# A change to a kernel

A Trainium2 kernel in raw Bass. Each change is traced through the code before it is run; then its result is given, and at the end why.

## The inputs

The reference program's inputs, by name, type and shape:

~~~text
x: float32 [64, 256, 256]
ctx_768: float32 [64, 77, 192]
L0_xattn_Wq: float32 [256, 512]
L0_xattn_Wk: float32 [192, 512]
L0_xattn_Wv: float32 [192, 512]
L0_xattn_Wo: float32 [512, 256]
L0_xattn_bo: float32 [256]
L0_ffn_sim_matrix: float32 [256, 16]
L0_ffn_gates: float32 [16]
L0_ffn_q_proj: float32 [16, 256, 64]
L0_ffn_k_proj: float32 [16, 256, 64]
L0_ffn_v_proj: float32 [16, 256, 64]
L0_ffn_o_proj: float32 [16, 64, 256]
~~~

## The kernel

This version passes the check below. Parts that the changes do not touch are left out, as marked.

~~~python
import concourse.bass as bass
from concourse import mybir
from concourse.alu_op_type import AluOpType as ALU
from contextlib import ExitStack
F32 = mybir.dt.float32
F32R = mybir.dt.float32r
U32 = mybir.dt.uint32
ACT = mybir.ActivationFunctionType
AX = mybir.AxisListType
def xattn_moe_kernel(nc, x, ctx_in, Wq, Wk, Wv, Wo, bo, sim_matrix, gates, q_proj, k_proj, v_proj, o_proj, out):
    B, T, C = x.shape
    NC, DC = ctx_in.shape[1:]
    P = 128
    NT = T // P
    CC = C // P
    INNER = Wq.shape[1]
    D = 64
# ... lines 18 to 24 stand in the diff
    DK = DC // 2
    RG = 32
    EPS = 1e-5
    TINY = 1e-12
# ... lines 29 to 40 stand in the diff
    def a_at(n, fill):
        return A_FILLS * n + fill + 1
    def b_at(n, fill):
# ... lines 44 to 55 stand in the diff
        return per_batch * n + which + 1
    def known(n):
        return isinstance(n, int)
# ... lines 59 to 61 left out
    with es:
        def sb(name, shape, dt=F32):
            return es.enter_context(nc.sbuf_tensor(name, shape, dt))
        def split(name, shape):
            return sb(name + "_hi", shape, F32R), sb(name + "_lo", shape, F32R)
        def sem(name):
            return es.enter_context(nc.semaphore(name))
        wq = split("wq", [P, CC, INNER])
        wk = split("wk", [DK, 2, INNER])
        wv = split("wv", [DK, 2, INNER])
        wo = split("wo", [P, HC, C])
        wqkv = split("wqkv", [P, CC, E, QKV])
        wo2 = split("wo2", [P, EP, C])
        wsim = split("wsim", [P, CC, E])
        bo_all = sb("bo_all", [P, C])
        sig = sb("sig", [P, E])
# ... lines 78 to 87 stand in the diff
        x2a = sb("x2a", [P, NT, C])
        x2b = sb("x2b", [P, NT, C])
        x2n = sb("x2n", [P, NT, C])
# ... lines 91 to 94 left out
        rn = sb("rn", [P, 3, NT])
        ct = sb("ct", [NC, DC])
# ... lines 97 to 110 stand in the diff
        z = sb("z", [P, NT, E])
        top = sb("top", [P, NT, 8])
# ... lines 113 to 120 left out
        w = sb("w", [P, NT, E])
        w_sum = sb("w_sum", [P, 2, NT])
        rw = sb("rw", [P, NT, E])
        rw_c = sb("rw_c", [P, NT, 2 * RG])
# ... lines 125 to 136 stand in the diff
        y = mix[:, EP - NT:EP, :]
        banks_a = [es.enter_context(nc.psum_tensor(f"bank_a{k}", [P, 512], F32)) for k in range(A_BANKS)]
        banks_b = [es.enter_context(nc.psum_tensor(f"bank_b{k}", [P, 512], F32)) for k in range(B_BANKS)]
        banks_c = [es.enter_context(nc.psum_tensor(f"bank_c{k}", [P, 512], F32)) for k in range(C_BANKS)]
        def bank_a(fill):
            return banks_a[fill % A_BANKS]
        def bank_b(fill):
            return banks_b[fill % B_BANKS]
        def bank_c(fill):
            return banks_c[fill % C_BANKS]
        a_fill, a_hi, a_evac = sem("a_fill"), sem("a_hi"), sem("a_evac")
        b_fill, b_hi, b_evac = sem("b_fill"), sem("b_hi"), sem("b_evac")
        c_fill, c_hi, c_evac = sem("c_fill"), sem("c_hi"), sem("c_evac")
        x_in, ct_in, y_out = sem("x_in"), sem("ct_in"), sem("y_out")
        ln_stats = [sem(f"ln_stats{k}") for k in (1, 2)]
        ln_var = [sem(f"ln_var{k}") for k in (1, 2)]
# ... lines 153 to 165 stand in the diff
        pad_done = sem("pad_done")
        passed = sem("passed")
# ... lines 168 to 173 stand in the diff
        SP_COLS = EP * T // 2
        stage = [mix[:, k * EP // 2:(k + 1) * EP // 2, :].rearrange("p a b -> p (a b)") for k in range(2)]
        E4 = E // 4
# ... lines 177 to 182 left out
        def chunked_piece(dst, src, n):
            rows, cols = src.shape[0], src.shape[2]
# ... lines 185 to 240 left out
        def _(pe):
            def product(dst, lhs, rhs, start=True, stop=True):
                nc.tensor.matmul(dst, lhs[1], rhs[0], start=start, stop=False)
                nc.tensor.matmul(dst, lhs[0], rhs[1], start=False, stop=False)
                return nc.tensor.matmul(dst, lhs[0], rhs[0], start=False, stop=stop)
# ... lines 246 to 253 stand in the diff
                        pe.wait_ge(b_evac, b_read(n, fill - B_BANKS))
                    else:
                        pe.wait_ge(b_evac, b_read(n - 1, fill - B_BANKS + B_FILLS))
            def ring_c(n, fill):
                if not (known(n) and n == 0 and fill < C_BANKS):
                    if fill >= C_BANKS:
                        pe.wait_ge(c_evac, c_read(n, fill - C_BANKS))
                    else:
                        pe.wait_ge(c_evac, c_read(n - 1, fill - C_BANKS + C_FILLS))
# ... lines 263 to 265 left out
            def a_xT(n):
                ring_a(n, A_XT)
                pe.wait_ge(ln_done[0], at(NT, n, NT - 1))
                for cc in range(CC):
                    for t in range(NT):
                        last = nc.tensor.transpose(bank_a(A_XT)[:, cc * T + t * P:cc * T + (t + 1) * P],
                                                   xn[:, t, cc * P:(cc + 1) * P], ident[:, :])
                last.then_inc(a_fill, 1)
            def a_cT(n):
                ring_a(n, A_CT)
                pe.wait_ge(ct_in, 16 * (n + 1))
                for k in range(2):
                    last = nc.tensor.transpose(bank_a(A_CT)[0:DK, k * P:k * P + NC], ct[:, k * DK:(k + 1) * DK],
                                               ident[0:NC, 0:NC])
                last.then_inc(a_fill, 1)
            def a_q(n, j):
# ... lines 282 to 288 stand in the diff
                        last = product(bank_a(fill)[:, k * T:(k + 1) * T],
                                       part(wq, slice(None), cc, slice(hc * P, (hc + 1) * P)),
                                       part(xT, slice(None), cc, slice(None)), cc == 0, cc == CC - 1)
                last.then_inc(a_fill, 1)
# ... lines 293 to 357 stand in the diff
                ring_b(n, B_XT)
                pe.wait_ge(ln_done[1], at(NT, n, NT - 1))
                for cc in range(CC):
                    for t in range(NT):
                        last = nc.tensor.transpose(bank_b(B_XT)[:, cc * T + t * P:cc * T + (t + 1) * P],
                                                   x2n[:, t, cc * P:(cc + 1) * P], ident[:, :])
                last.then_inc(b_fill, 1)
            def b_route(n):
# ... lines 366 to 393 left out
            def c_s(n):
                ring_c(n, C_S)
                pe.wait_ge(c_evac, c_read(n, C_QK))
                for t in range(NT):
                    keys = (t + 1) * P
                    last = product(bank_c(C_S)[:, t * P:t * P + keys], part(qkT, slice(None), 0, slice(t * P, (t + 1) * P)),
                                   part(qkT, slice(None), 1, slice(0, keys)))
                last.then_inc(c_fill, 1)
            def c_pT(n):
                ring_c(n, C_PT)
                pe.wait_ge(p2_ready, at(NT, n, NT - 1))
# ... lines 405 to 434 stand in the diff
                last.then_inc(c_fill, 1)
            def c_y(n):
                ring_c(n, C_Y)
                weights(n, W_O2)
                for t in range(NT):
                    for ep in range(EP):
                        if t == 0 and ep % 2 == 0:
                            pe.wait_ge(mix_lo, at(4, n, ep // 2))
                        last = product(bank_c(C_Y)[:, t * C:(t + 1) * C],
# ... lines 444 to 453 left out
            def step(i):
                h, a, b, c = i + 1, i, i - 1, i - 2
                def do_a(fn, *k):
                    if on(a):
                        fn(a, *k)
                def do_b(*js):
                    for j in js:
                        if on(b):
                            b_qkv(b, j)
# ... lines 463 to 487 stand in the diff
                do_b(3)
# ... lines 489 to 510 stand in the diff
                do_b(13)
                if on(h):
# ... lines 513 to 523 left out
        def _(act):
# ... lines 525 to 530 left out
            def a_part(n, fill, dst, src):
                act.wait_ge(a_fill, a_at(n, fill))
                nc.scalar.activation(dst, src, copy).then_inc(a_hi, 1)
            def a_xT(n):
                a_part(n, A_XT, xT[0][:, :, :].rearrange("p a b -> p (a b)"), bank_a(A_XT)[:, :])
            def a_cT(n):
                if known(n) and n == 0:
                    act.wait_ge(pad_done, 2)
                src = bank_a(A_CT)[0:DK, 0:2 * P].rearrange("p (a b) -> p a b", a=2)
                a_part(n, A_CT, cT[0][:, :, 0:NC], src[:, :, 0:NC])
# ... lines 541 to 560 stand in the diff
            def b_exp(n):
                act.wait_ge(g_ready, at(1, n, 0))
                nc.scalar.activation(w[:, :, :], g[:, :, :], ACT.Exp).then_inc(e_ready, 1)
            def c_part(n, fill, dst, src):
                act.wait_ge(c_fill, c_at(n, fill))
                nc.scalar.activation(dst, src, copy).then_inc(c_hi, 1)
            def c_qk(n):
                c_part(n, C_QK, qkT[0][:, :, :].rearrange("p a b -> p (a b)"), bank_c(C_QK)[0:D, :])
            def c_exp(n):
                for t in range(NT):
# ... lines 571 to 583 stand in the diff
            def step(i):
                h, a, b, c = i + 1, i, i - 1, i - 2
# ... lines 586 to 614 stand in the diff
            for i in range(-1, 3):
                step(i)
# ... lines 617 to 621 left out
        def _(dve):
            V = nc.vector
            V.memset(expo[:, 0:NT], -0.5).then_inc(consts, 1)
# ... lines 625 to 634 stand in the diff
            V.tensor_copy(sim_n[:, :], bank_b(B_ROUTE)[:, 0:E]).then_inc(sim_norm, 1)
            dve.wait_ge(sim_norm, 3)
            V.tensor_scalar(sim_n[:, :], sim_n[:, :], TINY, None, ALU.max).then_inc(sim_norm, 1)
            dve.wait_ge(sim_norm, 4)
            V.reciprocal(sim_n[:, :], sim_n[:, :]).then_inc(sim_step, 1)
# ... lines 640 to 668 left out
            def ln_b(k, n, src, dst):
                dve.wait_ge(ln_pow[k], at(1, n, 0))
                for t in range(NT):
                    V.tensor_scalar(dst[:, t, :], src[:, t, :], mv[k][:, t, 0:1], pow_out[k][:, 0, t:t + 1],
                                    ALU.subtract, ALU.mult).then_inc(ln_done[k], 1)
            def ln1_a(n):
                dve.wait_ge(x_in, 16 * (n + 1))
                ln_a(0, n, xt)
            def ln1_b(n):
                if not (known(n) and n == 0):
# ... lines 679 to 685 stand in the diff
                    dve.wait_ge(b_fill, b_at(n - 1, B_XT))
                ln_b(1, n, x2a, x2n)
                V.tensor_tensor(rn[:, 0, :], pow_out[1][:, 0, :], pow_out[1][:, 1, :], ALU.mult).then_inc(rn_step, 1)
# ... lines 689 to 692 left out
            def a_part(n, fill, pair, src):
                dve.wait_ge(a_hi, a_hi_at(n, fill))
                V.tensor_tensor(pair[1], src, pair[0].bitcast(F32), ALU.subtract).then_inc(a_evac, 1)
            def flat(pair, *at_):
                return [t[at_].rearrange("p a b -> p (a b)") for t in pair]
            def a_xT(n):
                a_part(n, A_XT, flat(xT, slice(None), slice(None), slice(None)), bank_a(A_XT)[:, :])
            def a_cT(n):
                src = bank_a(A_CT)[0:DK, 0:2 * P].rearrange("p (a b) -> p a b", a=2)
# ... lines 702 to 729 stand in the diff
                if not (known(n) and n == 0):
                    dve.wait_ge(x2_moved, at(1, n - 1, 0))
                V.tensor_tensor(x2a[:, :, :].rearrange("p a b -> p (a b)"), bank_a(A_Y)[:, :],
                                xb[:, :, :].rearrange("p a b -> p (a b)"), ALU.add).then_inc(a_evac, 1)
# ... lines 734 to 737 left out
            def b_route(n):
# ... lines 739 to 777 left out
            def c_part(n, fill, which, pair, src):
                dve.wait_ge(c_hi, at(3, n, which))
                V.tensor_tensor(pair[1], src, pair[0].bitcast(F32), ALU.subtract).then_inc(c_evac, 1)
            def c_qk(n):
                c_part(n, C_QK, 0, flat(qkT, slice(None), slice(None), slice(None)), bank_c(C_QK)[0:D, :])
            def c_s(n):
                dve.wait_ge(c_fill, c_at(n, C_S))
                apart(dve)
                for t in range(NT):
                    keys = slice(t * P, t * P + (t + 1) * P)
                    V.tensor_tensor_reduce(out=p2[:, keys], in0=bank_c(C_S)[:, keys], in1=causal[:, T - (t + 1) * P:T],
# ... lines 789 to 812 stand in the diff
                                aT2[:, :].unsqueeze(1).to_broadcast([P, 2, T]), ALU.mult).then_inc(c_evac, 1)
            def c_y(n):
                dve.wait_ge(c_fill, c_at(n, C_Y))
                dve.wait_ge(x2_moved, at(1, n, 0))
                V.tensor_tensor(y[:, :, :].rearrange("p a b -> p (a b)"), bank_c(C_Y)[:, :],
                                x2b[:, :, :].rearrange("p a b -> p (a b)"), ALU.add).then_inc(c_evac, 1)
            def step(i):
                h, a, b, c = i + 1, i, i - 1, i - 2
# ... lines 821 to 877 stand in the diff
            for i in range(-1, 3):
# ... lines 879 to 884 left out
        def _(pool):
            G = nc.gpsimd
# ... lines 887 to 911 left out
            def ln_pow_step(k, n):
                pool.wait_ge(ln_var[k], at(k + 1, n, k))
                m = (k + 1) * NT
                src = pow_in[k][:, :, :].rearrange("p a b -> p (a b)")[:, 0:m]
                dst = pow_out[k][:, :, :].rearrange("p a b -> p (a b)")[:, 0:m]
# ... lines 917 to 920 left out
                G.tensor_tensor(dst, src, expo[:, 0:m], ALU.pow).then_inc(ln_pow[k], 1)
            def a_xb(n):
                pool.wait_ge(x_in, 16 * (n + 1))
# ... lines 924 to 934 stand in the diff
                G.tensor_copy(x2b[:, :, :], x2a[:, :, :]).then_inc(x2_moved, 1)
            def b_route(n):
                pool.wait_ge(idx_ready, at(3, n, 2))
                apart(pool)
                G.tensor_scalar(z_top[:, :], top[:, :, 0], 0.0, None, ALU.max).then_inc(pool_step, 1)
                G.tensor_scalar(idle[:, :], top[:, :, 0], 0.0, None, ALU.is_le).then_inc(pool_step, 1)
# ... lines 941 to 957 left out
            def b_rw(n):
                pool.wait_ge(w_sum_ready, at(2, n, 1))
                if not (known(n) and n == 0):
                    pool.wait_ge(rw_c_ready, at(2, n - 1, 1))
                G.tensor_tensor(rw[:, :, :], w[:, :, :], w_sum[:, 1, :].unsqueeze(2).to_broadcast([P, NT, E]),
                                ALU.mult).then_inc(rw_ready, 1)
# ... lines 964 to 970 stand in the diff
            def b_sum(n, t):
                pool.wait_ge(b_evac, b_read(n, B_QKV + (t + 1) * EP - 1))
                if not (known(n) and n == 0):
                    pool.wait_ge(v2_ready, at(2, n - 1, 1))
                    pool.wait_ge(c_fill, c_at(n - 1, C_QK))
                G.tensor_tensor(qkv[:, t, :], acc[:, t, 0, :], acc[:, t, 1, :], ALU.add).then_inc(qkv_ready, 1)
            def c_v(n):
                pool.wait_ge(qkv_ready, at(NT, n, NT - 1))
# ... lines 979 to 987 stand in the diff
                                mixs[0].bitcast(F32)[:, 2 * j:2 * j + 2, :], ALU.subtract).then_inc(mix_lo, 1)
            def step(i):
                h, a, b, c = i + 1, i, i - 1, i - 2
                def do(n, fn, *k):
                    if on(n):
                        fn(n, *k)
# ... lines 994 to 1001 stand in the diff
                do(b, b_sum, 0)
# ... lines 1003 to 1031 left out
~~~

## The check

Each version is built for the chip and then run in the instruction-level simulator with its race detector on. The run must end, and the outputs must be finite and agree with the reference within bounds. A version can fail by a data race, a semaphore race, a deadlock, NaN or inf, wrong values, a read of memory that it has not written, or a refusal by the build. The simulator fills memory that was never written with NaN and refuses most reads of bytes that still belong to an earlier tile. The race detector takes semaphore waits and drains, with what follows from them, as order. Queue order serves between TensorE's matmuls and transposes, except in the row-tile case below; on another engine it does not order a compute instruction's write after an earlier compute instruction's read, whatever the distance. It also counts as data races, when nothing orders them, two engines on one PSUM bank and 32-partition quadrant, reads included; two matmuls from different row tiles of one tiling mode into one bank and quadrant; and two Pool instructions in which different Q7 cores both read or both write the same 16 partitions, the cores being counted from each operand's start partition. A wait on an engine's compute instruction covers its earlier compute instructions. Most reads of SBUF or PSUM bytes last written under another tensor's name are refused, padding included.

## Change 1, to the kernel above

~~~diff
--- before.py
+++ after.py
@@ -18,7 +18,6 @@
     H = INNER // D
     HC = INNER // P
     NCE = NC + NC % 2
-    DV = D + 2
     E = sim_matrix.shape[1]
     QKV = 3 * D
     EP = E // 2
@@ -29,12 +28,12 @@
     SCALE = D ** -0.5
     MASKED = -1e30
     BIG = 3e38
-    A_XT, A_CT, A_Q, A_K, A_V, A_S, A_AT, A_Y = 0, 1, 2, 4, 5, 6, 18, 20
-    A_PT, A_PV = (10, 11, 14, 15), (12, 13, 16, 17)
-    A_FILLS, A_BANKS = 21, 3
+    A_XT, A_CT, A_Q, A_K, A_V, A_KT, A_S, A_Y = 0, 1, 2, 4, 5, 6, 7, 17
+    A_PT, A_PV = (11, 12, 14, 15), (13, 16)
+    A_FILLS, A_BANKS = 18, 3
     B_XT, B_ROUTE, B_QKV = 0, 1, 2
     B_FILLS, B_BANKS = B_QKV + NT * EP, 3
-    C_QK, C_S, C_PT, C_PV, C_AT, C_RW, C_Y = 0, 1, 2, 3, 4, 5, 9
+    C_QK, C_S, C_RT, C_PT, C_PV, C_RW, C_Y = 0, 1, 2, 3, 4, 5, 9
     C_FILLS, C_BANKS = 10, 2
     assert A_FILLS % A_BANKS == 0 and B_FILLS % B_BANKS == 0 and C_FILLS % C_BANKS == 0
     HB = H // 2
@@ -44,12 +43,15 @@
         return B_FILLS * n + fill + 1
     def c_at(n, fill):
         return C_FILLS * n + fill + 1
+    def a_read(n, fill):
+        assert fill % A_FILLS != A_K
+        return (A_FILLS - 1) * n + fill + (1 if fill < A_K else 0)
     def b_read(n, fill):
         return (B_QKV + 2 * NT * EP) * n + (fill + 1 if fill < B_QKV else 2 * fill)
     def c_read(n, fill):
         return (C_FILLS + 1) * n + fill + (1 if fill < C_S else 2)
-    A_HI = {A_XT: 0, A_CT: 1, A_Q: 2, A_Q + 1: 3, A_K: 4, A_V: 5, A_PT[0]: 6, A_PT[1]: 7, A_PT[2]: 8,
-            A_PT[3]: 9, A_AT: 10, A_AT + 1: 11}
+    A_HI = {fill: k for k, fill in enumerate((A_XT, A_CT, A_Q, A_Q + 1, A_V, A_KT, A_PT[0], A_PT[1], A_PV[0],
+                                              A_PT[2], A_PT[3], A_PV[1]))}
     def a_hi_at(n, fill):
         return len(A_HI) * n + A_HI[fill] + 1
     def at(per_batch, n, which):
@@ -78,10 +80,7 @@
         ident = sb("ident", [P, P])
         causal = sb("causal", [P, T])
         expo = sb("expo", [P, 2 * NT])
-        iota_i = sb("iota_i", [P, E], mybir.dt.int32)
         iota = sb("iota", [P, E])
-        sim_n = sb("sim_n", [P, E])
-        half_e = sb("half_e", [P, E])
         xt = sb("xt", [P, NT, C])
         xb = sb("xb", [P, NT, C])
         xn = sb("xn", [P, NT, C])
@@ -97,14 +96,13 @@
         xT = split("xT", [P, CC, T])
         cT = split("cT", [DK, 2, NCE])
         qT = split("qT", [P, HC, T])
-        kT = split("kT", [P, HC, NCE])
-        v = split("v", [NC, H, DV])
+        kT = split("kT", [P, HC, 2, NCE])
+        v = split("v", [NC, HC, 3, D])
         s_max = sb("s_max", [P, 2 * NT, HB])
         probs = sb("probs", [P, NT, H, NC])
-        pT = split("pT", [NC, H, P])
-        r_sum = sb("r_sum", [P, 2 * NT, HB])
-        attn = sb("attn", [P, NT, HC, 2, D])
-        aT = split("aT", [P, NT, HC, P])
+        pT = split("pT", [NC, HB, T])
+        p_sum = sb("p_sum", [P, 2, 2, NT, HB])
+        aT = split("aT", [P, HC, T])
         x2T = split("x2T", [P, CC, T])
         rwT = sb("rwT", [2 * RG, T], F32R)
         sel = sb("sel", [2 * RG, EP, P], F32R)
@@ -125,12 +123,11 @@
         acc = sb("acc", [P, NT, 2, QKV])
         qkv = sb("qkv", [P, NT, QKV])
         qkT = split("qkT", [D, 2, T])
-        v2 = split("v2", [P, NT, D])
+        v2 = split("v2", [P, NT, 2, D])
         m2 = sb("m2", [P, NT])
         p2 = sb("p2", [P, P + T])
         p2_sum = sb("p2_sum", [P, 2, NT])
         p2T = split("p2T", [P, 3, P])
-        attn2 = sb("attn2", [P, NT, 2, D])
         aT2 = sb("aT2", [P, T])
         mix = sb("mix", [P, EP, T])
         mixs = split("mixs", [P, EP, T])
@@ -153,13 +150,14 @@
         ln_pow = [sem(f"ln_pow{k}") for k in (1, 2)]
         ln_done = [sem(f"ln_done{k}") for k in (1, 2)]
         rn_step = sem("rn_step")
+        k_ready = sem("k_ready")
         xb_ready, x2_moved = sem("xb_ready"), sem("x2_moved")
-        s_max_ready, p_ready, r_sum_ready = sem("s_max_ready"), sem("p_ready"), sem("r_sum_ready")
+        s_max_ready, p_exp, p_sum_ready, p_ready = sem("s_max_ready"), sem("p_exp"), sem("p_sum_ready"), sem("p_ready")
         top_ready, idx_ready = sem("top_ready"), sem("idx_ready")
         pool_step = sem("pool_step")
         g_ready, e_ready, w_ready, w_sum_ready = sem("g_ready"), sem("e_ready"), sem("w_ready"), sem("w_sum_ready")
         rw_ready, rw_c_ready, qkv_ready, v2_ready = sem("rw_ready"), sem("rw_c_ready"), sem("qkv_ready"), sem("v2_ready")
-        p2_ready, r2_ready, aT2_ready = sem("p2_ready"), sem("r2_ready"), sem("aT2_ready")
+        p2_exp, p2_sum_ready, p2_ready = sem("p2_exp"), sem("p2_sum_ready"), sem("p2_ready")
         mix_hi, mix_lo = sem("mix_hi"), sem("mix_lo")
         consts, wt_in, wt_hi, wt_ready = sem("consts"), [sem("wt_in0"), sem("wt_in1")], sem("wt_hi"), sem("wt_ready")
         small_in, sig_step, sim_step, sim_norm = sem("small_in"), sem("sig_step"), sem("sim_step"), sem("sim_norm")
@@ -168,6 +166,9 @@
         setup = acc[:, :, :, :].rearrange("p a b c -> p (a b c)")
         ones = setup[:, 0:P]
         sim_raw, sim_sq = [setup[:, P + k * CC * E:P + (k + 1) * CC * E].rearrange("p (a b) -> p a b", a=CC) for k in range(2)]
+        sim_n, half_e, iota_i = [setup[:, P + (2 * CC + k) * E:P + (2 * CC + k + 1) * E] for k in range(3)]
+        iota_i = iota_i.bitcast(mybir.dt.int32)
+        k_rows = probs[:, :, :, :].rearrange("p a b c -> p (a b c)")[0:NC, 0:INNER]
         sel_raw = probs[:, :, :, :].rearrange("p a b c -> p (a b c)")[0:2 * RG, 0:EP * P]
         def apart(eng):
             eng.sem_inc(passed, 1)
@@ -246,8 +247,12 @@
             def part(pair, *at_):
                 return [t[at_] for t in pair]
             def ring_a(n, fill):
-                if not (known(n) and n == 0 and fill < A_BANKS):
-                    pe.wait_ge(a_evac, a_at(n, fill - A_BANKS))
+                if fill - A_BANKS == A_K:
+                    pe.wait_ge(k_ready, at(1, n, 0))
+                elif fill >= A_BANKS:
+                    pe.wait_ge(a_evac, a_read(n, fill - A_BANKS))
+                elif not (known(n) and n == 0):
+                    pe.wait_ge(a_evac, a_read(n - 1, fill - A_BANKS + A_FILLS))
             def ring_b(n, fill):
                 if not (known(n) and n == 0 and fill < B_BANKS):
                     if fill >= B_BANKS:
@@ -282,7 +287,7 @@
                 fill = A_Q + j
                 ring_a(n, fill)
                 weights(n, W_Q)
-                pe.wait_ge(a_evac, a_at(n, A_XT))
+                pe.wait_ge(a_evac, a_read(n, A_XT))
                 for k in range(2):
                     hc = 2 * j + k
                     for cc in range(CC):
@@ -293,65 +298,62 @@
             def a_k(n):
                 ring_a(n, A_K)
                 weights(n, W_K)
-                pe.wait_ge(a_evac, a_at(n, A_CT))
-                for hc in range(HC):
-                    dst = bank_a(A_K)[:, hc * NCE:(hc + 1) * NCE]
-                    hs = slice(hc * P, (hc + 1) * P)
-                    for k in range(2):
-                        last = product(dst, part(wk, slice(None), k, hs), part(cT, slice(None), k, slice(None)), k == 0, k == 1)
+                pe.wait_ge(a_evac, a_read(n, A_CT))
+                for k in range(2):
+                    last = product(bank_a(A_K)[0:NC, :], part(cT, slice(None), k, slice(0, NC)),
+                                   part(wk, slice(None), k, slice(None)), k == 0, k == 1)
                 last.then_inc(a_fill, 1)
             def a_v(n):
                 ring_a(n, A_V)
                 weights(n, W_V)
-                dst = bank_a(A_V)[0:NC, :]
-                for k in range(2):
-                    last = product(dst, part(cT, slice(None), k, slice(0, NC)), part(wv, slice(None), k, slice(None)),
-                                   k == 0, k == 1)
+                for k in range(2):
+                    last = product(bank_a(A_V)[0:NC, :], part(cT, slice(None), k, slice(0, NC)),
+                                   part(wv, slice(None), k, slice(None)), k == 0, k == 1)
+                last.then_inc(a_fill, 1)
+            def a_kT(n):
+                ring_a(n, A_KT)
+                pe.wait_ge(k_ready, at(1, n, 0))
+                for hc in range(HC):
+                    last = nc.tensor.transpose(bank_a(A_KT)[:, hc * NCE:hc * NCE + NC], k_rows[:, hc * P:(hc + 1) * P],
+                                               ident[0:NC, 0:NC])
                 last.then_inc(a_fill, 1)
             def a_s(n, j):
-                fill, t = A_S + j, j // 2
+                fill, half, t = A_S + j, j // 2, j % 2
                 ring_a(n, fill)
-                pe.wait_ge(a_evac, a_at(n, A_K))
-                for k in range(HB):
-                    h = 2 * k + j % 2
-                    rows = slice((h % 2) * D, (h % 2 + 1) * D)
-                    last = product(bank_a(fill)[:, k * NCE:(k + 1) * NCE],
-                                   part(qT, rows, h // 2, slice(t * P, (t + 1) * P)), part(kT, rows, h // 2, slice(None)))
+                if known(n) and n == 0:
+                    pe.wait_ge(pad_done, 4)
+                pe.wait_ge(a_evac, a_read(n, A_KT))
+                for k in range(2):
+                    hc = 2 * half + k
+                    last = product(bank_a(fill)[:, k * 2 * NCE:(k + 1) * 2 * NCE],
+                                   part(qT, slice(None), hc, slice(t * P, (t + 1) * P)),
+                                   [w_[:, hc, :, :].rearrange("p a b -> p (a b)") for w_ in kT])
                 last.then_inc(a_fill, 1)
             def a_pT(n, j):
-                fill, t = A_PT[j], j // 2
+                fill, half, t = A_PT[j], j // 2, j % 2
                 ring_a(n, fill)
-                pe.wait_ge(p_ready, at(2 * NT, n, j))
+                pe.wait_ge(p_ready, at(2, n, half))
                 for k in range(HB):
-                    last = nc.tensor.transpose(bank_a(fill)[0:NC, k * P:(k + 1) * P],
-                                               probs[:, t, (j % 2) * HB + k, :], ident[:, :])
+                    last = nc.tensor.transpose(bank_a(fill)[0:NC, k * P:(k + 1) * P], probs[:, t, half * HB + k, :], ident[:, :])
                 last.then_inc(a_fill, 1)
-            def a_pv(n, j):
-                fill, t = A_PV[j], j // 2
+            def a_pv(n, half):
+                fill = A_PV[half]
                 ring_a(n, fill)
-                if known(n) and n == 0:
-                    pe.wait_ge(pad_done, 3)
-                pe.wait_ge(a_evac, a_at(n, A_PT[j]))
-                for k in range(HB):
-                    h = 2 * k + j % 2
-                    last = product(bank_a(fill)[:, k * DV:(k + 1) * DV],
-                                   part(pT, slice(None), (j % 2) * HB + k, slice(None)), part(v, slice(None), h, slice(None)))
-                last.then_inc(a_fill, 1)
-            def a_aT(n, t):
-                fill = A_AT + t
-                ring_a(n, fill)
-                pe.wait_ge(a_evac, a_at(n, A_PV[2 * t + 1]))
-                for hc in range(HC):
-                    last = nc.tensor.transpose(bank_a(fill)[:, hc * P:(hc + 1) * P],
-                                               attn[:, t, hc, :, :].rearrange("p a b -> p (a b)"), ident[:, :])
+                pe.wait_ge(a_evac, a_read(n, A_PT[2 * half + 1]))
+                for k in range(2):
+                    hc = 2 * half + k
+                    for odd in range(2):
+                        last = product(bank_a(fill)[:, k * T:(k + 1) * T],
+                                       [w_[:, hc, odd:odd + 2, :].rearrange("p a b -> p (a b)") for w_ in v],
+                                       part(pT, slice(None), 2 * k + odd, slice(None)), odd == 0, odd == 1)
                 last.then_inc(a_fill, 1)
             def a_y(n):
                 ring_a(n, A_Y)
                 weights(n, W_O)
-                pe.wait_ge(a_evac, a_at(n, A_AT + 1))
+                pe.wait_ge(a_evac, a_read(n, A_PV[1]))
                 for t in range(NT):
                     for hc in range(HC):
-                        last = product(bank_a(A_Y)[:, t * C:(t + 1) * C], part(aT, slice(None), t, hc, slice(None)),
+                        last = product(bank_a(A_Y)[:, t * C:(t + 1) * C], part(aT, slice(None), hc, slice(t * P, (t + 1) * P)),
                                        part(wo, slice(None), hc, slice(None)), hc == 0, hc == HC - 1)
                 last.then_inc(a_fill, 1)
             def b_xT(n):
@@ -405,30 +407,24 @@
                 for k in range(3):
                     last = nc.tensor.transpose(bank_c(C_PT)[:, k * P:(k + 1) * P], p2[:, k * P:(k + 1) * P], ident[:, :])
                 last.then_inc(c_fill, 1)
+            def c_rT(n):
+                ring_c(n, C_RT)
+                pe.wait_ge(rw_c_ready, at(2, n, 1))
+                apart(pe)
+                for t in range(NT):
+                    last = nc.tensor.transpose(bank_c(C_RT)[0:2 * RG, t * P:(t + 1) * P], rw_c[:, t, :], ident[:, :])
+                last.then_inc(c_fill, 1)
             def c_pv(n):
                 ring_c(n, C_PV)
                 pe.wait_ge(c_evac, c_read(n, C_PT))
                 pe.wait_ge(v2_ready, at(2, n, 1))
-                product(bank_c(C_PV)[:, 0:D], part(p2T, slice(None), 0, slice(None)), part(v2, slice(None), 0, slice(None)))
-                product(bank_c(C_PV)[:, D:2 * D], part(p2T, slice(None), 1, slice(None)),
-                        part(v2, slice(None), 0, slice(None)), True, False)
-                product(bank_c(C_PV)[:, D:2 * D], part(p2T, slice(None), 2, slice(None)),
-                        part(v2, slice(None), 1, slice(None)), False, True).then_inc(c_fill, 1)
-            def c_aT(n):
-                ring_c(n, C_AT)
-                pe.wait_ge(rw_c_ready, at(2, n, 1))
-                apart(pe)
-                for t in range(NT):
-                    nc.tensor.transpose(bank_c(C_AT)[0:2 * RG, T + t * P:T + (t + 1) * P], rw_c[:, t, :], ident[:, :])
-                pe.wait_ge(c_evac, c_read(n, C_PV))
-                for t in range(NT):
-                    last = nc.tensor.transpose(bank_c(C_AT)[:, t * P:(t + 1) * P],
-                                               attn2[:, t, :, :].rearrange("p a b -> p (a b)"), ident[:, :])
-                last.then_inc(c_fill, 1)
+                vs = [[w_[:, t, :, :].rearrange("p a b -> p (a b)") for w_ in v2] for t in range(NT)]
+                product(bank_c(C_PV)[:, 0:T], vs[0], [w_[:, 0:2, :].rearrange("p a b -> p (a b)") for w_ in p2T], True, False)
+                product(bank_c(C_PV)[:, P:T], vs[1], part(p2T, slice(None), 2, slice(None)), False, True).then_inc(c_fill, 1)
             def c_rw(n, j):
                 fill = C_RW + j
                 ring_c(n, fill)
-                pe.wait_ge(c_evac, c_read(n, C_AT))
+                pe.wait_ge(c_evac, c_read(n, C_RT))
                 for k in range(2):
                     last = nc.tensor.matmul(bank_c(fill)[:, k * T:(k + 1) * T], sel[:, 2 * j + k, :], rwT[:, :],
                                             start=True, stop=True)
@@ -463,25 +459,26 @@
                 def do_c(fn, *k):
                     if on(c):
                         fn(c, *k)
+                do_a(a_q, 0)
                 do_c(c_qk)
-                do_a(a_q, 0)
-                do_c(c_s)
+                do_a(a_q, 1)
                 if on(b):
                     b_route(b)
-                do_a(a_q, 1)
+                do_c(c_s)
                 do_a(a_k)
+                do_a(a_v)
+                do_c(c_rT)
+                do_a(a_kT)
                 do_c(c_pT)
-                do_a(a_v)
-                do_c(c_pv)
                 do_a(a_s, 0)
                 do_a(a_s, 1)
-                do_c(c_aT)
+                do_c(c_pv)
                 do_b(0)
+                do_a(a_s, 2)
                 do_c(c_rw, 0)
-                do_a(a_s, 2)
                 do_b(1)
+                do_a(a_s, 3)
                 do_c(c_rw, 1)
-                do_a(a_s, 3)
                 do_b(2)
                 do_c(c_rw, 2)
                 do_a(a_pT, 0)
@@ -489,22 +486,17 @@
                 do_c(c_rw, 3)
                 do_a(a_pT, 1)
                 do_b(4)
+                do_a(a_pv, 0)
                 do_b(5)
-                do_a(a_pv, 0)
-                do_a(a_pv, 1)
                 do_a(a_pT, 2)
                 do_b(6)
                 do_a(a_pT, 3)
                 do_b(7)
                 do_c(c_y)
-                do_a(a_pv, 2)
-                do_a(a_pv, 3)
-                do_b(8)
-                do_a(a_aT, 0)
-                do_b(9)
-                do_a(a_aT, 1)
+                do_a(a_pv, 1)
+                do_b(8, 9)
+                do_a(a_y)
                 do_b(10, 11)
-                do_a(a_y)
                 do_b(12)
                 if on(h):
                     a_xT(h)
@@ -541,20 +533,29 @@
             def a_q(n, j):
                 a_part(n, A_Q + j, qT[0][:, 2 * j:2 * j + 2, :].rearrange("p a b -> p (a b)"), bank_a(A_Q + j)[:, :])
             def a_k(n):
-                a_part(n, A_K, kT[0][:, :, :].rearrange("p a b -> p (a b)"), bank_a(A_K)[:, 0:HC * NCE])
+                act.wait_ge(a_fill, a_at(n, A_K))
+                nc.scalar.activation(k_rows, bank_a(A_K)[0:NC, :], copy).then_inc(k_ready, 1)
             def a_v(n):
                 if known(n) and n == 0:
-                    act.wait_ge(pad_done, 3)
-                a_part(n, A_V, v[0][:, :, 0:D], bank_a(A_V)[0:NC, :].rearrange("p (a b) -> p a b", a=H))
+                    act.wait_ge(pad_done, 4)
+                a_part(n, A_V, v[0][:, :, 0:3:2, :], bank_a(A_V)[0:NC, :].rearrange("p (a b c) -> p a b c", a=HC, b=2))
+            def a_kT(n):
+                act.wait_ge(a_fill, a_at(n, A_KT))
+                for k in range(2):
+                    rows = slice(k * D, (k + 1) * D)
+                    src = bank_a(A_KT)[rows, 0:HC * NCE].rearrange("p (a b) -> p a b", a=HC)[:, :, 0:NC]
+                    last = nc.scalar.activation(kT[0][rows, :, k, 0:NC], src, copy)
+                last.then_inc(a_hi, 1)
             def a_exp(n, j):
-                act.wait_ge(a_evac, a_at(n, A_S + j))
-                hs = slice((j % 2) * HB, (j % 2 + 1) * HB)
-                nc.scalar.activation(probs[:, j // 2, hs, :], probs[:, j // 2, hs, :], ACT.Exp,
-                                     scale=SCALE).then_inc(p_ready, 1)
+                half, t = j // 2, j % 2
+                act.wait_ge(a_evac, a_read(n, A_S + j))
+                nc.scalar.activation(probs[:, t, half * HB:(half + 1) * HB, :], probs[:, t, half * HB:(half + 1) * HB, :],
+                                     ACT.Exp, scale=SCALE).then_inc(p_exp, 1)
             def a_pT(n, j):
-                a_part(n, A_PT[j], pT[0][:, (j % 2) * HB:(j % 2 + 1) * HB, :].rearrange("p a b -> p (a b)"), bank_a(A_PT[j])[0:NC, :])
-            def a_aT(n, t):
-                a_part(n, A_AT + t, aT[0][:, t, :, :].rearrange("p a b -> p (a b)"), bank_a(A_AT + t)[:, :])
+                t = j % 2
+                a_part(n, A_PT[j], pT[0][:, :, t * P:(t + 1) * P], bank_a(A_PT[j])[0:NC, :].rearrange("p (a b) -> p a b", a=HB))
+            def a_pv(n, half):
+                a_part(n, A_PV[half], aT[0][:, 2 * half:2 * half + 2, :].rearrange("p a b -> p (a b)"), bank_a(A_PV[half])[:, :])
             def b_xT(n):
                 act.wait_ge(b_fill, b_at(n, B_XT))
                 nc.scalar.activation(x2T[0][:, :, :].rearrange("p a b -> p (a b)"), bank_b(B_XT)[:, :], copy).then_inc(b_hi, 1)
@@ -571,13 +572,14 @@
                     keys = slice(t * P, t * P + (t + 1) * P)
                     act.wait_ge(c_evac, c_read(n, C_S) - NT + 1 + t)
                     nc.scalar.activation(p2[:, keys], p2[:, keys], ACT.Exp, bias=m2[:, t:t + 1], scale=-1.0,
-                                         accum_out=p2_sum[:, 0, t:t + 1]).then_inc(p2_ready, 1)
+                                         accum_out=p2_sum[:, 0, t:t + 1]).then_inc(p2_exp, 1)
             def c_pT(n):
                 c_part(n, C_PT, p2T[0][:, :, :].rearrange("p a b -> p (a b)"), bank_c(C_PT)[:, 0:3 * P])
-            def c_aT(n):
-                act.wait_ge(c_fill, c_at(n, C_AT))
-                nc.scalar.activation(aT2[:, :], bank_c(C_AT)[:, 0:T], copy).then_inc(aT2_ready, 1)
-                nc.scalar.activation(rwT[:, :], bank_c(C_AT)[0:2 * RG, T:2 * T], copy).then_inc(c_hi, 1)
+            def c_rT(n):
+                c_part(n, C_RT, rwT[:, :], bank_c(C_RT)[0:2 * RG, 0:T])
+            def c_pv(n):
+                act.wait_ge(c_fill, c_at(n, C_PV))
+                nc.scalar.activation(aT2[:, :], bank_c(C_PV)[:, 0:T], copy).then_inc(c_evac, 1)
             def c_mix(n, j):
                 act.wait_ge(c_evac, c_read(n, C_RW + j))
                 nc.scalar.activation(mixs[0][:, 2 * j:2 * j + 2, :], mix[:, 2 * j:2 * j + 2, :], copy).then_inc(mix_hi, 1)
@@ -586,29 +588,31 @@
                 def do(n, fn, *k):
                     if on(n):
                         fn(n, *k)
+                do(a, a_q, 0)
                 do(c, c_qk)
-                do(a, a_q, 0)
+                do(a, a_q, 1)
                 do(c, c_exp)
-                do(a, a_q, 1)
                 do(b, b_exp)
                 do(a, a_k)
+                do(a, a_v)
+                do(c, c_rT)
+                do(a, a_kT)
                 do(c, c_pT)
-                do(a, a_v)
                 do(a, a_exp, 0)
                 do(a, a_exp, 1)
-                do(c, c_aT)
+                do(c, c_pv)
+                do(a, a_exp, 2)
                 do(c, c_mix, 0)
-                do(a, a_exp, 2)
+                do(a, a_exp, 3)
                 do(c, c_mix, 1)
-                do(a, a_exp, 3)
                 do(a, a_pT, 0)
                 do(c, c_mix, 2)
                 do(a, a_pT, 1)
                 do(c, c_mix, 3)
+                do(a, a_pv, 0)
                 do(a, a_pT, 2)
                 do(a, a_pT, 3)
-                do(a, a_aT, 0)
-                do(a, a_aT, 1)
+                do(a, a_pv, 1)
                 do(h, a_xT)
                 do(h, a_cT)
                 do(a, b_xT)
@@ -625,10 +629,10 @@
             V.memset(expo[:, NT:2 * NT], 0.5).then_inc(consts, 1)
             V.memset(ones[:, :], 1.0).then_inc(consts, 1)
             for k in range(2):
-                V.memset(cT[k].bitcast(F32)[:, :, NC:NCE], 0.0)
-                V.memset(v[k].bitcast(F32)[:, :, D:DV], 0.0).then_inc(pad_done, 1)
-            dve.wait_ge(pad_done, 2)
-            V.memset(v[0].bitcast(F32)[:, :, D:D + 1], 1.0).then_inc(pad_done, 1)
+                V.memset(cT[k].bitcast(F32)[:, :, NC:NCE], 0.0).then_inc(pad_done, 1)
+            for k in range(2):
+                V.memset(v[k].bitcast(F32)[:, :, :, :], 0.0)
+                V.memset(kT[k].bitcast(F32)[:, :, :, :], 0.0).then_inc(pad_done, 1)
             dve.wait_ge(small_in, 48)
             V.tensor_tensor(sim_sq[:, :, :], sim_raw[:, :, :], sim_raw[:, :, :], ALU.mult).then_inc(sim_step, 1)
             dve.wait_ge(sim_norm, 1)
@@ -679,7 +683,7 @@
                     dve.wait_ge(a_fill, a_at(n - 1, A_XT))
                 ln_b(0, n, xt, xn)
             def ln2_a(n):
-                dve.wait_ge(a_evac, a_at(n, A_Y))
+                dve.wait_ge(a_evac, a_read(n, A_Y))
                 ln_a(1, n, x2a)
             def ln2_b(n):
                 if not (known(n) and n == 0):
@@ -702,28 +706,36 @@
                 a_part(n, A_CT, [t[:, :, 0:NC] for t in cT], src[:, :, 0:NC])
             def a_q(n, j):
                 a_part(n, A_Q + j, flat(qT, slice(None), slice(2 * j, 2 * j + 2), slice(None)), bank_a(A_Q + j)[:, :])
-            def a_k(n):
-                a_part(n, A_K, flat(kT, slice(None), slice(None), slice(None)), bank_a(A_K)[:, 0:HC * NCE])
             def a_v(n):
-                a_part(n, A_V, [t[:, :, 0:D] for t in v], bank_a(A_V)[0:NC, :].rearrange("p (a b) -> p a b", a=H))
+                a_part(n, A_V, [w_[:, :, 0:3:2, :] for w_ in v],
+                       bank_a(A_V)[0:NC, :].rearrange("p (a b c) -> p a b c", a=HC, b=2))
+            def a_kT(n):
+                dve.wait_ge(a_hi, a_hi_at(n, A_KT))
+                for k in range(2):
+                    rows = slice(k * D, (k + 1) * D)
+                    src = bank_a(A_KT)[rows, 0:HC * NCE].rearrange("p (a b) -> p a b", a=HC)[:, :, 0:NC]
+                    last = V.tensor_tensor(kT[1][rows, :, k, 0:NC], src, kT[0].bitcast(F32)[rows, :, k, 0:NC], ALU.subtract)
+                last.then_inc(a_evac, 1)
             def a_s(n, j):
+                half, t = j // 2, j % 2
                 src = bank_a(A_S + j)[:, 0:HB * NCE].rearrange("p (a b) -> p a b", a=HB)[:, :, 0:NC]
                 dve.wait_ge(a_fill, a_at(n, A_S + j))
                 V.tensor_reduce(s_max[:, j, :], src, AX.X, ALU.max).then_inc(s_max_ready, 1)
                 dve.wait_ge(s_max_ready, at(2 * NT, n, j))
-                V.tensor_tensor(probs[:, j // 2, (j % 2) * HB:(j % 2 + 1) * HB, :], src,
+                V.tensor_tensor(probs[:, t, half * HB:(half + 1) * HB, :], src,
                                 s_max[:, j, :].unsqueeze(2).to_broadcast([P, HB, NC]), ALU.subtract).then_inc(a_evac, 1)
+            def a_psum(n, half):
+                dve.wait_ge(p_exp, at(2 * NT, n, 2 * half + 1))
+                V.tensor_reduce(p_sum[:, half, 0, :, :], probs[:, :, half * HB:(half + 1) * HB, :], AX.X,
+                                ALU.add).then_inc(p_sum_ready, 1)
+                dve.wait_ge(p_sum_ready, at(4, n, 2 * half))
+                V.reciprocal(p_sum[:, half, 1, :, :], p_sum[:, half, 0, :, :]).then_inc(p_sum_ready, 1)
             def a_pT(n, j):
-                a_part(n, A_PT[j], flat(pT, slice(None), slice((j % 2) * HB, (j % 2 + 1) * HB), slice(None)), bank_a(A_PT[j])[0:NC, :])
-            def a_pv(n, j):
-                src = bank_a(A_PV[j])[:, 0:HB * DV].rearrange("p (a b) -> p a b", a=HB)
-                dve.wait_ge(a_fill, a_at(n, A_PV[j]))
-                V.reciprocal(r_sum[:, j, :], src[:, :, D]).then_inc(r_sum_ready, 1)
-                dve.wait_ge(r_sum_ready, at(2 * NT, n, j))
-                V.tensor_tensor(attn[:, j // 2, :, j % 2, :], src[:, :, 0:D],
-                                r_sum[:, j, :].unsqueeze(2).to_broadcast([P, HB, D]), ALU.mult).then_inc(a_evac, 1)
-            def a_aT(n, t):
-                a_part(n, A_AT + t, flat(aT, slice(None), t, slice(None), slice(None)), bank_a(A_AT + t)[:, :])
+                t = j % 2
+                a_part(n, A_PT[j], [w_[:, :, t * P:(t + 1) * P] for w_ in pT],
+                       bank_a(A_PT[j])[0:NC, :].rearrange("p (a b) -> p a b", a=HB))
+            def a_pv(n, half):
+                a_part(n, A_PV[half], flat(aT, slice(None), slice(2 * half, 2 * half + 2), slice(None)), bank_a(A_PV[half])[:, :])
             def a_y(n):
                 dve.wait_ge(a_fill, a_at(n, A_Y))
                 dve.wait_ge(xb_ready, at(1, n, 0))
@@ -789,24 +801,22 @@
                                            scale=-SCALE, scalar=BIG, op0=ALU.add, op1=ALU.min,
                                            accum_out=m2[:, t:t + 1]).then_inc(c_evac, 1)
             def c_pT(n):
-                c_part(n, C_PT, 1, flat(p2T, slice(None), slice(None), slice(None)), bank_c(C_PT)[:, 0:3 * P])
-            def c_pv(n):
-                dve.wait_ge(p2_ready, at(NT, n, NT - 1))
-                V.reciprocal(p2_sum[:, 1, :], p2_sum[:, 0, :]).then_inc(r2_ready, 1)
-                dve.wait_ge(c_fill, c_at(n, C_PV))
-                dve.wait_ge(r2_ready, at(2, n, 0))
-                V.tensor_scalar(attn2[:, 0, :, :], bank_c(C_PV)[:, 0:D].unsqueeze(1).to_broadcast([P, 2, D]),
-                                p2_sum[:, 1, 0:1], None, ALU.mult).then_inc(r2_ready, 1)
-                V.tensor_scalar(attn2[:, 1, :, :], bank_c(C_PV)[:, D:2 * D].unsqueeze(1).to_broadcast([P, 2, D]),
-                                p2_sum[:, 1, 1:2], None, ALU.mult).then_inc(c_evac, 1)
-            def c_aT(n):
+                c_part(n, C_PT, 2, flat(p2T, slice(None), slice(None), slice(None)), bank_c(C_PT)[:, 0:3 * P])
+            def c_p(n):
+                dve.wait_ge(p2_exp, at(NT, n, NT - 1))
+                V.reciprocal(p2_sum[:, 1, :], p2_sum[:, 0, :]).then_inc(p2_sum_ready, 1)
+                dve.wait_ge(p2_sum_ready, at(1, n, 0))
+                for t in range(NT):
+                    keys = slice(t * P, t * P + (t + 1) * P)
+                    V.tensor_scalar(p2[:, keys], p2[:, keys], p2_sum[:, 1, t:t + 1], None, ALU.mult).then_inc(p2_ready, 1)
+            def c_rT(n):
                 rows = slice(RG, 2 * RG)
-                dve.wait_ge(c_hi, at(3, n, 2))
-                V.tensor_tensor(rwT[rows, :], bank_c(C_AT)[rows, T:2 * T], rwT.bitcast(F32)[rows, :],
+                dve.wait_ge(c_hi, at(3, n, 1))
+                V.tensor_tensor(rwT[rows, :], bank_c(C_RT)[rows, 0:T], rwT.bitcast(F32)[rows, :],
                                 ALU.subtract).then_inc(c_evac, 1)
             def c_mix(n, j):
                 dve.wait_ge(c_fill, c_at(n, C_RW + j))
-                dve.wait_ge(aT2_ready, at(1, n, 0))
+                dve.wait_ge(c_evac, c_read(n, C_PV))
                 if j == 3 and not (known(n) and n == 0):
                     dve.wait_ge(y_out, 16 * n)
                 V.tensor_tensor(mix[:, 2 * j:2 * j + 2, :], bank_c(C_RW + j)[:, :].rearrange("p (a b) -> p a b", a=2),
@@ -821,57 +831,55 @@
                 def do(n, fn, *k):
                     if on(n):
                         fn(n, *k)
+                do(a, a_q, 0)
                 do(c, c_qk)
-                do(a, a_q, 0)
+                do(a, a_q, 1)
+                do(b, b_route)
                 do(c, c_s)
-                do(b, b_route)
-                do(a, a_q, 1)
-                do(a, a_k)
+                do(a, a_v)
+                do(c, c_rT)
+                do(c, c_p)
+                do(b, b_wsum)
+                do(a, a_kT)
                 do(c, c_pT)
-                do(b, b_wsum)
-                do(a, a_v)
-                do(c, c_pv)
                 do(a, a_s, 0)
                 do(a, a_s, 1)
-                do(c, c_aT)
                 do(b, b_qkv, 0)
+                do(a, a_psum, 0)
+                do(a, a_s, 2)
                 do(c, c_mix, 0)
-                do(a, a_s, 2)
                 do(b, b_qkv, 1)
+                do(a, a_s, 3)
                 do(c, c_mix, 1)
-                do(a, a_s, 3)
                 do(b, b_qkv, 2)
+                do(a, a_psum, 1)
+                do(c, c_mix, 2)
                 do(a, a_pT, 0)
-                do(c, c_mix, 2)
                 do(b, b_qkv, 3)
+                do(c, c_mix, 3)
                 do(a, a_pT, 1)
-                do(c, c_mix, 3)
                 do(b, b_qkv, 4)
+                do(a, a_pv, 0)
                 do(b, b_qkv, 5)
-                do(a, a_pv, 0)
-                do(a, a_pv, 1)
-                do(h, ln1_a)
                 do(a, a_pT, 2)
                 do(b, b_qkv, 6)
+                do(h, ln1_a)
                 do(a, a_pT, 3)
                 do(b, b_qkv, 7)
                 do(h, ln1_b)
                 do(c, c_y)
-                do(a, a_pv, 2)
-                do(a, a_pv, 3)
+                do(a, a_pv, 1)
                 do(b, b_qkv, 8)
-                do(a, a_aT, 0)
                 do(b, b_qkv, 9)
-                do(a, a_aT, 1)
+                do(a, a_y)
+                do(a, ln2_a)
                 do(b, b_qkv, 10)
                 do(b, b_qkv, 11)
-                do(a, a_y)
-                do(a, ln2_a)
                 do(b, b_qkv, 12)
+                do(a, ln2_b)
                 do(h, a_xT)
                 do(b, b_qkv, 13)
                 do(h, a_cT)
-                do(a, ln2_b)
                 do(b, b_qkv, 14)
                 do(b, b_qkv, 15)
                 do(a, b_xT)
@@ -924,11 +932,11 @@
                 if known(n) and n == 0:
                     pool.wait_ge(small_in, 48)
                 else:
-                    pool.wait_ge(a_evac, a_at(n - 1, A_Y))
+                    pool.wait_ge(a_evac, a_read(n - 1, A_Y))
                 G.tensor_tensor(xb[:, :, :], xt[:, :, :], bo_all[:, :].unsqueeze(1).to_broadcast([P, NT, C]),
                                 ALU.add).then_inc(xb_ready, 1)
             def x2_move(n):
-                pool.wait_ge(a_evac, a_at(n, A_Y))
+                pool.wait_ge(a_evac, a_read(n, A_Y))
                 if not (known(n) and n == 0):
                     pool.wait_ge(c_evac, c_read(n - 1, C_Y))
                 apart(pool)
@@ -964,7 +972,7 @@
             def b_rw_copy(n):
                 pool.wait_ge(rw_ready, at(1, n, 0))
                 if not (known(n) and n == 0):
-                    pool.wait_ge(c_fill, c_at(n - 1, C_AT))
+                    pool.wait_ge(c_fill, c_at(n - 1, C_RT))
                 apart(pool)
                 for k in range(2):
                     G.tensor_copy(rw_c[:, :, k * RG:k * RG + E], rw[:, :, :]).then_inc(rw_c_ready, 1)
@@ -979,9 +987,15 @@
                 if not (known(n) and n == 0):
                     pool.wait_ge(c_fill, c_at(n - 1, C_PV))
                 apart(pool)
-                G.tensor_copy(v2[0][:, :, :], qkv[:, :, 2 * D:QKV]).then_inc(v2_ready, 1)
+                v_in = qkv[:, :, 2 * D:QKV].unsqueeze(2).to_broadcast([P, NT, 2, D])
+                G.tensor_copy(v2[0][:, :, :, :], v_in).then_inc(v2_ready, 1)
                 pool.wait_ge(v2_ready, at(2, n, 0))
-                G.tensor_tensor(v2[1][:, :, :], qkv[:, :, 2 * D:QKV], v2[0].bitcast(F32)[:, :, :], ALU.subtract).then_inc(v2_ready, 1)
+                G.tensor_tensor(v2[1][:, :, :, :], v_in, v2[0].bitcast(F32)[:, :, :, :], ALU.subtract).then_inc(v2_ready, 1)
+            def a_p(n, half):
+                pool.wait_ge(p_sum_ready, at(4, n, 2 * half + 1))
+                part = probs[:, :, half * HB:(half + 1) * HB, :]
+                G.tensor_tensor(part, part, p_sum[:, half, 1, :, :].unsqueeze(3).to_broadcast([P, NT, HB, NC]),
+                                ALU.mult).then_inc(p_ready, 1)
             def c_mix(n, j):
                 pool.wait_ge(mix_hi, at(4, n, j))
                 G.tensor_tensor(mixs[1][:, 2 * j:2 * j + 2, :], mix[:, 2 * j:2 * j + 2, :],
@@ -994,8 +1008,12 @@
                 do(c, c_v)
                 do(b, b_route)
                 do(b, b_rw)
-                for j in range(4):
-                    do(c, c_mix, j)
+                do(a, a_p, 0)
+                do(c, c_mix, 0)
+                do(c, c_mix, 1)
+                do(a, a_p, 1)
+                do(c, c_mix, 2)
+                do(c, c_mix, 3)
                 do(b, b_rw_copy)
                 if on(h):
                     ln_pow_step(0, h)
~~~

### Trace

1. Hunks, in order.
 - Constants: DV goes. Ring A shrinks from 21 to 18 fills on 3 banks (A_KT is new, the aT fills go, A_PV falls from four fills to two). Ring C keeps 10 fills on 2 banks, with C_RT at 2 and C_AT gone. `a_read` is new and `A_HI` is re-listed.
 - Buffers: sim_n, half_e and iota_i become views of acc. kT, v, v2 grow; pT, aT are reshaped. attn, attn2, r_sum go; p_sum is new. k_rows is a view of probs.
 - Semaphores: k_ready, p_exp, p_sum_ready, p2_exp, p2_sum_ready are new; r_sum_ready, r2_ready, aT2_ready go.
 - PE: ring_a, a_q's wait, a_k, a_v, a_kT, a_s, a_pT, a_pv, a_y, c_rT, c_pv, c_rw's wait and the order; a_aT and c_aT go.
 - ACT: a_k, a_v, a_kT, a_exp, a_pT, a_pv, c_exp's increment, c_rT, c_pv and the order; a_aT and c_aT go.
 - DVE: memsets, ln2_a's wait, a_v, a_kT, a_s, a_psum, a_pT, a_pv, c_pT's c_hi index, c_p, c_rT, c_mix's wait and the order; a_k, a_aT, c_pv and c_aT go.
 - Pool: a_read waits, b_rw_copy's wait, c_v, a_p and the order.

2. Shapes. `for k in range(2)` with `bank_c(C_Y)[:, t * C:(t + 1) * C]` fits C = T = 256, NT = 2, CC = 2. INNER = 512, H = 8, HC = HB = 4; four C_RW fills of two give EP = 8, E = 16. sel_raw needs 1024 columns of probs, so NC >= 64; the odd/even code suggests a value such as 77, NCE = 78.

3. Ring A counts. a_evac gets 17 increments per batch: XT, CT, Q0, Q1, V, KT, S0-3, PT0, PT1, PV0, PT2, PT3, PV1, Y. `a_read` gives XT 1, Q1 4, V 5, KT 6, S0 7, PT0 11, PV0 13, PV1 16, Y 17. DVE's order is exactly that. PE issues fills 2 to 17 in number order, then XT and CT of h. Fill 7 reuses A_K's bank and waits on k_ready. Fills 0, 1, 2 of n wait on 15, 16, 17 of n-1. No call passes A_K to the assert. A_HI has 12 entries, and ACT runs q0, q1, v, kT, pT0, pT1, pv0, pT2, pT3, pv1, then xT, cT of h: matched.

4. Ring C. c_evac has 11 per batch: QK 1, S 2-3, RT 4, PT 5, PV 6, RW 7-10, Y 11. PV's increment now comes from ACT, the others from DVE. Can the two engines' increments swap? PE's c_pv waits for C_PT (5), ACT waits for `c_at(n, C_PV)`, so 6 follows 5. DVE's first c_mix waits for `c_read(n, C_PV)` before giving 7. The sequence is total. c_hi: QK 0, RT 1, PT 2, and ACT's order agrees.

5. k_rows. ACT writes probs[0:NC], columns 0-511, after a_fill A_K of n. The last readers of probs in n-1 are PE's a_pT, whose fills precede A_K; Pool's multiply and DVE's sum precede those through p_ready. PE's a_kT waits k_ready. DVE's a_s writes probs only after fill A_S, behind a_kT. For batch 0 the sel_raw reader is in lines left out; whether it precedes ACT's write is not printed. PE's `weights(n, W_K)` stands before A_K, but its lines are not printed either.

6. kT and v initial bytes. DVE zeroes all of v and kT; pad_done reaches 2 after cT and 4 after both. ACT's a_cT waits 2 and a_v waits 4, and a_kT follows it on ACT. DVE's own later writes to kT[1] and v[1] pass through a_hi from ACT, so they are ordered after the memsets. Writes touch only rows k*64..k*64+63 of plane k, columns 0:NC; zeros stay in the off-diagonal and pad columns. PE waits pad_done 4 and KT in a_s, so the 156 moving columns are all written.

7. Attention arithmetic. a_s gives head 2hc from plane 0 and 2hc+1 from plane 1, 4 x 78 = 312 columns in one bank. Each column group finishes before the next start, as the Trainium skill's PSUM page requires for groups that each begin with a start and share a bank and quadrant. Correct.

8. pT is shared by the two halves. ACT's a_pT(2) overwrites it after fill 14, and a_pv(0) is fill 13 on PE, so the readers are done. DVE follows by a_hi. aT of n-1 was read by A_Y of n-1, an earlier fill.

9. Softmax sums. p_exp is 4n+j+1; a_psum waits for 2 and 4. p_sum_ready counts 1, 2 for half 0 and 3, 4 for half 1; the reciprocal waits on its own reduction and Pool on the reciprocal. Pool's in-place multiply covers [128,2,4,77] from partition 0, three free dimensions, no PSUM. p_ready 1, 2 release PE per half. Overwriting p_sum in n+1 comes after p_exp, hence after PE, hence after Pool.

10. Self-attention. p2 is scaled in columns 0:128 and 128:384, two p2_ready increments, and c_pT waits for both. c_pv puts key tile 0 into 256 columns, and key tile 1 adds to columns 128:256 with start=False, where the bits are set. Columns 0:128 never see stop=True: does that matter? The PSUM page says last_mm has no observable effect on hardware, which closes the values there. The output rows are D doubled, the layout aT2 had. aT2's overwrite waits C_PV, whose PE side waited C_RT of n, past all mixes of n-1. v2's doubled writes wait c_fill C_PV of n-1.

11. rwT and rw_c. ACT fills 64 rows from bank C_RT, DVE replaces rows 32-63 after c_hi, PE's c_rw waits C_RT. Pool's rw_c copy waits for C_RT of n-1. rw_c of c was made in the preceding step, so c_rT does not wait on this step's Pool.

12. Cycles in a middle step. PE pT0 needs psum0, which needs exp0 and exp1, ahead of DVE's mixes. rw1 needs ACT c_pv; rw2 needs mix0; PE issues rw2 before pT0 and DVE runs mix2 before pT0. Pool's a_p 1 sits behind c_mix 0 and 1: their mix_hi come from ACT before pT0, without needing a_p 1. exp3 precedes mix1 on ACT; psum1 follows mix1 on DVE. ln2_b moves earlier; the Pool tail is left out, but b_sum 1 needs b_qkv 15 both before and after, and x2_move and ln_pow need only work already issued. No cycle appears in printed lines.

13. acc views: 128 + 64 + 48 = 240 of 768 columns, disjoint. DVE overwrites acc in step 1. The last setup readers are partly unseen.

14. Space, with NC = 77: kT +2496, v +1920, v2 +1024, p_sum +128; attn -4096, attn2 -1024, r_sum -64, small views -192: net +192 bytes. Printed buffers come to about 211,700 bytes per partition, against about 212,800. About 1,100 bytes remain for the small tensors in lines left out (statistics, routing), so the total cannot be formed; it is tight but not shown to overflow.

15. Weighing. Counts, banks, initial bytes and cycles all close. The riskiest new access is ACT's write of k_rows into probs; `act.wait_ge(a_fill, a_at(n, A_K))` closes it between batches. What remains open is in the unseen lines, the sel_raw reader and acc's setup readers among them, and a tight space total. No printed line fails, so the forecast is a pass.

Verdict before the run: it passes the check (chance of passing: 71 in 100).

### Result

The version passed the check.

## Why change 1 passed

A near version failed with a semaphore race:

~~~text
SemaphoreRace: Activation (I-2814) increments semaphore 102:a_evac from 4 to 5 and is not ordered after PE (I-227)'s wait for it >= 3, which can be met by DVE (I-3313) (incremented it to 3) and also by this update: on hardware the wait may pass after either.
~~~

From that version to this one (the hunks that bear on the fault; 8 others are left out):

~~~diff
--- before.py
+++ after.py
@@ -44,9 +44,12 @@
     def c_at(n, fill):
         return C_FILLS * n + fill + 1
+    def a_read(n, fill):
+        assert fill % A_FILLS != A_K
+        return (A_FILLS - 1) * n + fill + (1 if fill < A_K else 0)
     def b_read(n, fill):
         return (B_QKV + 2 * NT * EP) * n + (fill + 1 if fill < B_QKV else 2 * fill)
     def c_read(n, fill):
         return (C_FILLS + 1) * n + fill + (1 if fill < C_S else 2)
-    A_HI = {fill: k for k, fill in enumerate((A_XT, A_CT, A_Q, A_Q + 1, A_K, A_V, A_KT, A_PT[0], A_PT[1], A_PV[0],
+    A_HI = {fill: k for k, fill in enumerate((A_XT, A_CT, A_Q, A_Q + 1, A_V, A_KT, A_PT[0], A_PT[1], A_PV[0],
                                               A_PT[2], A_PT[3], A_PV[1]))}
     def a_hi_at(n, fill):
@@ -148,4 +151,5 @@
         ln_done = [sem(f"ln_done{k}") for k in (1, 2)]
         rn_step = sem("rn_step")
+        k_ready = sem("k_ready")
         xb_ready, x2_moved = sem("xb_ready"), sem("x2_moved")
         s_max_ready, p_exp, p_sum_ready, p_ready = sem("s_max_ready"), sem("p_exp"), sem("p_sum_ready"), sem("p_ready")
@@ -244,6 +248,10 @@
                 return [t[at_] for t in pair]
             def ring_a(n, fill):
-                if not (known(n) and n == 0 and fill < A_BANKS):
-                    pe.wait_ge(a_evac, a_at(n, fill - A_BANKS))
+                if fill - A_BANKS == A_K:
+                    pe.wait_ge(k_ready, at(1, n, 0))
+                elif fill >= A_BANKS:
+                    pe.wait_ge(a_evac, a_read(n, fill - A_BANKS))
+                elif not (known(n) and n == 0):
+                    pe.wait_ge(a_evac, a_read(n - 1, fill - A_BANKS + A_FILLS))
             def ring_b(n, fill):
                 if not (known(n) and n == 0 and fill < B_BANKS):
@@ -305,5 +313,5 @@
             def a_kT(n):
                 ring_a(n, A_KT)
-                pe.wait_ge(a_evac, a_at(n, A_K))
+                pe.wait_ge(k_ready, at(1, n, 0))
                 for hc in range(HC):
                     last = nc.tensor.transpose(bank_a(A_KT)[:, hc * NCE:hc * NCE + NC], k_rows[:, hc * P:(hc + 1) * P],
@@ -527,5 +535,5 @@
             def a_k(n):
                 act.wait_ge(a_fill, a_at(n, A_K))
-                nc.scalar.activation(k_rows, bank_a(A_K)[0:NC, :], copy).then_inc(a_evac, 1)
+                nc.scalar.activation(k_rows, bank_a(A_K)[0:NC, :], copy).then_inc(k_ready, 1)
             def a_v(n):
                 if known(n) and n == 0:
~~~

The easiest place to break was the count on `a_evac`. The new `a_k` is emptied by ScalarE alone, while every other ring-A fill ends in a VectorE increment of `a_evac`.

In the near version that ScalarE copy ended in `.then_inc(a_evac, 1)`. It waited only for `act.wait_ge(a_fill, a_at(n, A_K))`, so in batch 0 it did not depend on VectorE having finished A_Q. The message shows Activation's step from 4 to 5 not ordered after PE's wait for >= 3. That wait is likely the ring wait of A_V, `a_at(0, 2)` = 3. PE issues `a_k` before it, so the copy can finish first and stand in for VectorE's third increment.

Now the copy ends in `.then_inc(k_ready, 1)`. `a_read` skips A_K and gives XT 1, CT 2, Q 3 and 4, V 5, KT 6, up to Y 17, all from VectorE in that order. The two waits that concern A_K's bank or rows use `pe.wait_ge(k_ready, at(1, n, 0))`: `ring_a` for fill 7, and `a_kT`.

The rule comes from the message and the check: a count must not be reachable by an increment that is ordered neither after the wait nor after the increments that the wait counted. `c_evac` does mix ScalarE and VectorE, but there PE's `c_read(n, C_PT)` and VectorE's `c_read(n, C_PV)` force the order.

On a chip. No chip run of this version is shown, and a pass in the simulator leaves that open.

The trace in hindsight. Step 3 decided the case: 17 increments in VectorE's order, with A_K moved to `k_ready`. It did not ask why A_K had left the count. Step 4 asked the two-engine question of `c_evac` only, and step 15 named the `k_rows` write as the riskiest access, so the near version's race was closed without being named.

The pass settles, for the simulator, step 5's unseen reader of `sel_raw`, step 13's unseen setup readers of `acc` and step 14's space. Step 14's figures recount to 211,696 bytes and a net 192 when NC is 77 and DC is 192. NC = 77 in step 2 was a guess, and steps 5, 12 and 13 rested partly on left-out lines.

To carry over. When one ring fill comes to be emptied by another engine, check whether its increment of the shared evacuation count can come before the other engine's earlier ones; if so, a wait for a lower count is sound only where that increment is ordered after the wait or after the increments that the wait counted.
